# A change to a kernel

A Trainium2 kernel in raw Bass. Each change is traced through the code before it is run; then its result is given, and at the end why.

## The inputs

The reference program's inputs, by name, type and shape:

~~~text
x: float32 [64, 64, 128]
ctx_1024: float32 [64, 64, 128]
mask_Bx1x1xS2_bk0: bool [64, 1, 1, 64]
L0_xattn_Wq: float32 [128, 128]
L0_xattn_bq: float32 [128]
L0_xattn_Wk: float32 [128, 128]
L0_xattn_bk: float32 [128]
L0_xattn_Wv: float32 [128, 128]
L0_xattn_bv: float32 [128]
L0_ffn_Wr: float32 [8, 128]
L0_ffn_Wg: float32 [8, 128, 128]
L0_ffn_Wu: float32 [8, 128, 128]
L0_ffn_Wd: float32 [8, 128, 128]
L0_ffn_Sg: float32 [128, 128]
L0_ffn_Su: float32 [128, 128]
L0_ffn_Sd: float32 [128, 128]
L1_xattn_Wq: float32 [128, 128]
L1_xattn_bq: float32 [128]
L1_xattn_Wk: float32 [128, 128]
L1_xattn_bk: float32 [128]
L1_xattn_Wv: float32 [128, 128]
L1_xattn_bv: float32 [128]
L1_xattn_Wo: float32 [128, 128]
L1_xattn_bo: float32 [128]
L1_xattn_m_k: float32 [1, 64, 128]
L1_xattn_m_v: float32 [1, 64, 128]
L1_ffn_Wqkv: float32 [384, 128]
L1_ffn_bqkv: float32 [384]
L1_ffn_Wo: float32 [128, 128]
L1_ffn_bo: float32 [128]
L1_ffn_g1: float32 [128]
L1_ffn_be1: float32 [128]
L1_ffn_g2: float32 [128]
L1_ffn_be2: float32 [128]
L1_ffn_Wg: float32 [8, 128]
L1_ffn_W1: float32 [8, 128, 512]
L1_ffn_b1: float32 [8, 512]
L1_ffn_W2: float32 [8, 512, 128]
L1_ffn_b2: float32 [8, 128]
~~~

## The kernel

This version passes the check below. Parts that the changes do not touch are left out, as marked.

~~~python
from contextlib import ExitStack
import numpy as np
import concourse.bass as bass
from concourse import mybir
ALU = mybir.AluOpType
ACT = mybir.ActivationFunctionType
AX = mybir.AxisListType
F32 = mybir.dt.float32
BF16 = mybir.dt.bfloat16
U8 = mybir.dt.uint8
P = 128
S = 64
B = 64
N = B * S
T = N // P
GT = 4
GW = GT * P
G = T // GT
EPS = 1e-5
H = 16
DK = P // H
M = 64
# ... lines 23 to 28 stand in the diff
C_BQ, C_BK, C_XBQ, C_XBK, C_MBQ, C_MBK, C_HEAD = range(7)
C_HEAD4 = C_HEAD + 16
NCOLS = C_HEAD4 + 4
def wait(eng, sem, value):
    if isinstance(value, int) and value <= 0:
        return
    eng.wait_ge(sem, value)
def program(nc, x, ctxT, maskrow, wA, wB, wC, memT, mem, wF, w1, w2, b1, b2, rows, cols, out):
    with ExitStack() as ctx:
        def sb(name, shape, dt=F32):
            return ctx.enter_context(nc.sbuf_tensor(name, shape, dt))
        def sem(name):
            return ctx.enter_context(nc.semaphore(name))
        def pair(name):
            return [sem(f"{name}{i}") for i in range(2)]
        bank = ctx.enter_context(nc.psum_tensor("bank", [P, 8, 512], F32))
        X = sb("X", [P, T, P])
        wA_s = sb("wA_s", [P, 3, P])
        rows_s = sb("rows_s", [P, NROWS, P])
        cols_s = sb("cols_s", [P, NCOLS])
        ident = sb("ident", [P, P])
        neghalf = sb("neghalf", [P, GT])
        st = sb("st", [P, 2, GT, 6])
        lsum = sb("lsum", [P, 2, GT, 2])
        ldif = sb("ldif", [P, 2, GT])
        mean = sb("mean", [P, 2, GT])
        ve = sb("ve", [P, 2, GT])
        rstd = sb("rstd", [P, 2, GT])
        xn = sb("xn", [P, 2, GT, P])
        xnT = sb("xnT", [P, 2, GW])
        ctxb = sb("ctxb", [P, 2, GW])
        qT = sb("qT", [P, 2, GW])
        kT = sb("kT", [P, 2, GW])
        vS = sb("vS", [P, 2, GT, P])
        mx = sb("mx", [P, 2, GT])
        ss = sb("ss", [P, 2, GT, S])
        pbd = sb("pbd", [P, 2, GT, P])
        pT = sb("pT", [P, 2, GT, P])
        rs = sb("rs", [P, 2, GT])
        ri = sb("ri", [P, 2, GT])
        NE = E + 1
        big = sb("big", [P, E * 4 * P])
# ... lines 71 to 74 left out
        desc = sb("desc", [P, GT, E])
        le = sb("le", [P, 2, GT, E])
        r8 = [sb(f"r8{i}", [P, GT, E]) for i in range(4)]
        r1 = [sb(f"r1{i}", [P, GT]) for i in range(6)]
        comb = sb("comb", [P, 2, GT, E])
        th = sb("th", [P, 2, GW])
        ga = sb("ga", [P, 2, GW])
        hT = sb("hT", [P, 2, GW])
# ... lines 83 to 94 left out
        csub = sb("csub", [P, 2, 4, P])
# ... lines 96 to 102 left out
        x3 = nc.dram_tensor("x3", (N, P), F32, kind="Internal").ap()
        x3_t = x3.rearrange("(t p) d -> p t d", p=P)
        wF_s = sb("wF_s", [P, 4 * P + E])
        at = [0]
        def part(shape):
            n = int(np.prod(shape))
            v = arena[:, at[0]:at[0] + n]
            at[0] += n
            names = "abcd"[:len(shape)]
            return v.rearrange(f"p ({' '.join(names)}) -> p {' '.join(names)}", **dict(zip(names, shape)))
        xg = part([2, GT, P])
        dbq = sb("dbq", [P, 4])
        q4 = part([2, H4, GW])
        v4 = sb("v4", [P, 2, GT, H4 * (D4 + 1)])
        dmx = sb("dmx", [P, 2, 8])
        dsub = part([2, 8, S])
# ... lines 119 to 132 stand in the diff
        id_zero, id_ready, const_ready = sem("id_zero"), sem("id_ready"), sem("const_ready")
# ... lines 134 to 147 stand in the diff
            for part in ahead:
                part(0, 0, 0)
            def call(g, par, half, half1, last=False):
                def nxt(k):
                    if not last:
                        ahead[k](g + 1, 1 - par, half1)
                main(g, par, half, nxt)
            call(0, 0, 0, 0)
            with eng.Fori(0, (G - 2) // 2) as i:
# ... lines 157 to 205 stand in the diff
                i = nc.tensor.transpose(bank[:, 0, t * P:(t + 1) * P], xn[:, par, t, :], ident[:])
            i.then_inc(n["tr"], 1)
        block = ctx.enter_context(nc.Block())
        @block.sync
        def _(sp):
# ... lines 211 to 213 left out
            def a_load(g, par, half):
# ... lines 215 to 217 left out
                sp.dma_start(ctxb[:, par, :], ctxT[:, bass.ds(g * GW, GW)]).then_inc(a["ctx"][par], 16)
            steps(sp, [a_load], lambda g, par, half, nxt: nxt(0))
            sp.dma_start(wB_s[:], wB).then_inc(wB_in, 16)
            sp.dma_start(wC_s[:], wC.rearrange("p (i d) -> p i d", i=4)).then_inc(wC_in, 16)
# ... lines 222 to 227 stand in the diff
                sp.dma_start(ctxb[:, par, :], ctxT[:, bass.ds(g * GW, GW)]).then_inc(c["ctx"][par], 16)
            def c_store(g, par, half, nxt):
                nxt(0)
                sp.wait_ge(c["xo"], g + 1)
# ... lines 232 to 239 stand in the diff
            def rows_of(dram, g, n):
# ... lines 241 to 259 stand in the diff
        @block.gpsimd
        def _(pool):
            nc.gpsimd.memset(ident[:], 0.0).then_inc(id_zero, 1)
            pool.wait_ge(id_zero, 1)
            nc.gpsimd.affine_select(out=ident[:], in_=ident[:], compare_op=ALU.not_equal, fill=1.0, base=0,
                                    pattern=[[-1, P]], channel_multiplier=1).then_inc(id_ready, 1)
            nc.gpsimd.memset(neghalf[:], -0.5).then_inc(const_ready, 1)
            nc.gpsimd.memset(pbd[:], 0.0).then_inc(const_ready, 1)
# ... lines 268 to 273 stand in the diff
            pool.wait_ge(const_ready, 3)
            for n in (a, b, c):
                steps(pool, [lambda g, par, half: pool_rstd(pool, n, g, par)], lambda g, par, half, nxt: nxt(0))
            pool.wait_ge(c["s"], 16 * G)
            nc.gpsimd.memset(dP[:], 0.0).then_inc(d["const"], 1)
# ... lines 279 to 293 stand in the diff
                dve.wait_ge(a["x"][par], 16 * (half + 1))
                layer_norm_rows(dve, a, g, par)
# ... lines 296 to 300 left out
            def a_main(g, par, half, nxt):
                dve.wait_ge(a["s"], g + 1)
                s = bank[:, 4, 0:GT * S].rearrange("p (t k) -> p t k", t=GT)
                nc.vector.tensor_reduce(mx[:, par, :], s, AX.X, ALU.max).then_inc(a["mx"], 1)
                dve.wait_ge(a["mx"], g + 1)
                wait(dve, a["exp"], g - 1)
                nc.vector.tensor_tensor(ss[:, par], s, mx[:, par, :].unsqueeze(2).to_broadcast([P, GT, S]),
# ... lines 308 to 318 stand in the diff
                    i = nc.vector.scalar_tensor_tensor(xt, bank[:, 6, t * P:(t + 1) * P], ri[:, par, t:t + 1], xt,
                                                       ALU.mult, ALU.add)
                i.then_inc(a["xo"], 1)
# ... lines 322 to 326 left out
            def b_logits(g, par, half):
                lg = bank[:, 1, 0:GT * E].rearrange("p (t e) -> p t e", t=GT)
                dve.wait_ge(b["logit"], g + 1)
                nc.vector.tensor_reduce(r1[0][:], lg, AX.X, ALU.max).then_inc(b["lmax"], 1)
# ... lines 331 to 336 left out
                def then(i):
                    step[0] += 1
                    i.then_inc(b["route"], 1)
                    dve.wait_ge(b["route"], ROUTE * g + step[0])
# ... lines 341 to 363 left out
                nc.vector.scalar_tensor_tensor(rest, one2, 0.5, e8, ALU.mult, ALU.mult).then_inc(b["route"], 1)
                dve.wait_ge(b["route"], ROUTE * g + ROUTE)
                nc.vector.tensor_tensor(comb[:, par], rest, spread(r), ALU.mult).then_inc(b["comb"], 1)
# ... lines 367 to 376 left out
                        nc.vector.scalar_tensor_tensor(xt, o, 0.5, xt, ALU.mult, ALU.add).then_inc(b["acc"], 1)
# ... lines 378 to 421 left out
                def part(g, par, half):
                    dve.wait_ge(c["qT"], g + 1)
                    wait(dve, c["s"], 16 * (g - 1))
                    for h in range(8 * k, 8 * k + 8):
                        i = nc.vector.tensor_scalar(qx[:, par, :, h * S:(h + 1) * S],
                                                    qT[:, par, :].rearrange("p (b s) -> p b s", b=NB),
                                                    cols_s[:, C_HEAD + h:C_HEAD + h + 1], None, ALU.mult)
                    if k:
                        i.then_inc(c["qx"], 1)
                return part
            def c_value(k):
                def part(g, par, half):
                    dve.wait_ge(c["v"], 2 * g + k + 1)
                    wait(dve, c["pv"], 16 * (g - 1))
                    nb = NB // 2
                    v = v1[0:S, par, k * nb:(k + 1) * nb, :].rearrange("p b (h d) -> p b h d", h=H)
                    bias = rows_s[0:S, R_XBV, :].rearrange("p (h d) -> p h d", h=H).unsqueeze(1)
                    for n in range(nb):
                        i = nc.vector.tensor_tensor(
                            v[:, n, :, 0:DK], bank[0:S, 0, n * P:(n + 1) * P].rearrange("p (h d) -> p h d", h=H),
                            rows_s[0:S, R_XBV, :].rearrange("p (h d) -> p h d", h=H), ALU.add)
                    i.then_inc(c["vS"], 1)
# ... lines 444 to 468 left out
                    nc.vector.tensor_reduce(cmx[:, j % 2, :], s, AX.X, ALU.max).then_inc(c["mx"], 1)
# ... lines 470 to 497 left out
            def d_value(g, par, half):
                dve.wait_ge(d["v"], g + 1)
                wait(dve, d["pv"], 4 * (g - 1))
                bias = rows_s[:, R_QKVBV, :].rearrange("p (h d) -> p h d", h=H4)
                for t in range(GT):
                    i = nc.vector.tensor_tensor(
# ... lines 504 to 509 stand in the diff
                    dve.wait_ge(d["s"], 2 * g + m + 1)
                    nc.vector.tensor_reduce(dmx[:, m, :], s, AX.X, ALU.max).then_inc(d["mx"], 1)
                    dve.wait_ge(d["mx"], 2 * g + m + 1)
                    wait(dve, d["exp"], 2 * g + m - 1)
# ... lines 514 to 519 stand in the diff
                    nc.vector.reciprocal(drv[:, m].rearrange("p (h t) -> p h t", h=2), o[:, :, :, D4]).then_inc(d["rv"], 1)
                    dve.wait_ge(d["rv"], 2 * g + m + 1)
                    wait(dve, d["otr"], g)
                    for h in range(2):
                        i = nc.vector.tensor_tensor(
                            dOa[:, :, (2 * m + h) * D4:(2 * m + h + 1) * D4], o[:, h, :, 0:D4],
# ... lines 526 to 586 stand in the diff
                act.wait_ge(a["tr"], g + 1)
                wait(act, a["q"], g - 1)
                nc.scalar.copy(xnT[:, par, :], bank[:, 0, :]).then_inc(a["xnT"], 1)
                act.wait_ge(a["k"], g + 1)
                nc.scalar.activation(kT[:, par, :], bank[:, 2, :], ACT.Identity,
                                     bias=cols_s[:, C_BK:C_BK + 1]).then_inc(a["kT"], 1)
            def a_qT(g, par, half):
                act.wait_ge(a["q"], g + 1)
                nc.scalar.activation(qT[:, par, :], bank[:, 1, :], ACT.Identity,
                                     bias=cols_s[:, C_BQ:C_BQ + 1]).then_inc(a["qT"], 1)
# ... lines 597 to 683 left out
            def d_qT(g, par, half):
# ... lines 685 to 688 left out
                                             scale=cols_s[:, C_HEAD4 + h:C_HEAD4 + h + 1])
                i.then_inc(d["qT"], 1)
# ... lines 691 to 696 stand in the diff
                    wait(act, d["ptr"], 4 * (g - 1) + 2 * m + 2)
                    for n in range(2):
                        h = slice(n * S, (n + 1) * S)
# ... lines 700 to 705 stand in the diff
                    wait(act, d["pv"], w - 1)
                    nc.scalar.copy(cPT[:, h % 2, :], bank[:, 6 + h % 2, :]).then_inc(d["pT"], 1)
# ... lines 708 to 710 left out
                wait(act, d["wo"], g)
                nc.scalar.copy(cOT[:], bank[:, 2, :]).then_inc(d["oT"], 1)
                nxt(1)
            nc.scalar.activation(dbq[:], cols_s[:, C_HEAD4:C_HEAD4 + 4], ACT.Copy,
# ... lines 715 to 742 stand in the diff
                pe.wait_ge(a["xn"], g + 1)
                wait(pe, a["xnT"], g)
                transpose_xn(pe, a, g, par)
                pe.wait_ge(a["ctx"][par], 16 * (half + 1))
# ... lines 747 to 798 left out
                def down(u):
                    w, pu = NE * g + u, (par + u) % 2
                    pe.wait_ge(b["h"], w + 1)
                    wait(pe, b["acc"], w - 1)
                    for t in range(GT):
                        i = nc.tensor.matmul(bank[:, 6 + pu, t * P:(t + 1) * P], hT[:, pu, t * P:(t + 1) * P],
                                             wdown[:, u, :], start=True, stop=True)
                    i.then_inc(b["down"], 1)
# ... lines 807 to 839 left out
                def part(g, par, half):
                    pe.wait_ge(c["kT"], g + 1)
                    if k:
                        pe.wait_ge(c["vS"], 2 * g + 1)
                    for n in range(NB // 2):
                        m = (k * NB // 2 + n) * S
                        i = nc.tensor.matmul(bank[0:S, 0, n * P:(n + 1) * P], ctxb[:, par, m:m + S], wC_s[:, 2, :],
                                             start=True, stop=True)
                    i.then_inc(c["v"], 1)
# ... lines 849 to 948 left out
            def d_turn(g, par, half):
# ... lines 950 to 955 left out
                nc.tensor.matmul(bank[:, 0, :], wF_s[:, P:2 * P], xnT[:, par, :], start=True, stop=True).then_inc(d["k"], 1)
            def d_v(g, par, half):
                pe.wait_ge(d["qT"], g + 1)
                for t in range(GT):
# ... lines 960 to 965 stand in the diff
                for m in range(2):
                    for h in range(2):
                        for t in range(GT):
                            for n in range(2):
                                k = (2 * t + n) * S
                                i = nc.tensor.matmul(
# ... lines 972 to 982 stand in the diff
                                             v4[:, par, t, h * (D4 + 1):(h + 1) * (D4 + 1)], start=True, stop=True)
                    i.then_inc(d["pv"], 1)
# ... lines 985 to 1002 left out
                for t in range(GT):
                    i = nc.tensor.matmul(bank[:, 3, t * P:(t + 1) * P], cOT[:, t * P:(t + 1) * P], wF_s[:, 3 * P:4 * P],
                                         start=True, stop=True)
# ... lines 1006 to 1064 stand in the diff
    a = {k: np.asarray(v) for k, v in inputs.items()}
    cat = lambda parts: np.ascontiguousarray(np.concatenate([p.reshape(P, -1) for p in parts], axis=1))
    bqkv = a["L1_ffn_bqkv"].reshape(3, P)
    arrays = {
# ... lines 1069 to 1075 left out
        "memT": np.ascontiguousarray(a["L1_xattn_m_k"][0].T),
        "mem": np.ascontiguousarray(a["L1_xattn_m_v"][0]),
# ... lines 1078 to 1084 stand in the diff
            a["L1_ffn_be1"], a["L1_ffn_g2"], a["L1_ffn_be2"]]).reshape(1, -1), (P, NROWS * P))),
        "cols": np.ascontiguousarray(np.stack([a["L0_xattn_bq"], a["L0_xattn_bk"], a["L1_xattn_bq"],
# ... lines 1087 to 1099 left out
~~~

## The check

Each version is built for the chip and then run in the instruction-level simulator with its race detector on. The run must end, and the outputs must be finite and agree with the reference within bounds. A version can fail by a data race, a semaphore race, a deadlock, NaN or inf, wrong values, a read of memory that it has not written, or a refusal by the build. The simulator fills memory that was never written with NaN and refuses most reads of bytes that still belong to an earlier tile. The race detector takes semaphore waits and drains, with what follows from them, as order. Queue order serves between TensorE's matmuls and transposes, except in the row-tile case below; on another engine it does not order a compute instruction's write after an earlier compute instruction's read, whatever the distance. It also counts as data races, when nothing orders them, two engines on one PSUM bank and 32-partition quadrant, reads included; two matmuls from different row tiles of one tiling mode into one bank and quadrant; and two Pool instructions in which different Q7 cores both read or both write the same 16 partitions, the cores being counted from each operand's start partition. A wait on an engine's compute instruction covers its earlier compute instructions. Most reads of SBUF or PSUM bytes last written under another tensor's name are refused, padding included.

## Change 1, to the kernel above

~~~diff
--- before.py
+++ after.py
@@ -23,6 +23,7 @@
 VW = DK + 1
 NEG = -1e30
 E = 8
+NT = T + E
 WQ, WK, WV = range(3)
 R_BV, R_XBV, R_XBO, R_QKVBV, R_BO, R_G1, R_BE1, R_G2, R_BE2 = range(9)
 NROWS = 9
@@ -119,14 +120,37 @@
         dP = part([16, P])
         drv = sb("drv", [P, 2, 8])
         dOa = sb("dOa", [P, GT, P])
-        z = sb("z", [P, GT, P])
+        z = ss[:].rearrange("p i t k -> p (i t k)").rearrange("p (t d) -> p t d", t=GT)
         ys = xg
-        mT = sb("mT", [P, GW])
-        b1_s = sb("b1_s", [P, 4 * E])
-        b2_s = sb("b2_s", [P, P])
+        yT = ga[:, 1, :]
+        mall = sb("mall", [P, T, E])
+        xs = nc.dram_tensor("xs", (NT * P, P), F32, kind="Internal").ap()
+        os = nc.dram_tensor("os", (NT * P, P), F32, kind="Internal").ap()
+        b1_s = part([E * 4 * P])
+        b2_s = hT[:].rearrange("p i w -> p (i w)")
+        before = sb("before", [P, P])
+        ones = sb("ones", [P, 2 * P])
+        zero = sb("zero", [P, P])
+        starts_i = sb("starts_i", [P, T], mybir.dt.int32)
+        starts = sb("starts", [P, T])
+        tiles_i = sb("tiles_i", [P, NT], mybir.dt.int32)
+        tiles = sb("tiles", [P, NT])
+        flat = csub[:].rearrange("p i u k -> p (i u k)")
+        cum, cumx, pos = [flat[:, i * E * T:(i + 1) * E * T].rearrange("p (e t) -> p e t", e=E) for i in range(3)]
+        big8 = th[:, 0, 0:NT * E].rearrange("p (j e) -> p j e", e=E)
+        n8 = [sb(f"n8{i}", [P, E]) for i in range(5)]
+        slotf = sb("slotf", [P, T])
+        slot = sb("slot", [P, T], mybir.dt.uint32)
+        tef = sb("tef", [P, NT])
+        te = sb("te", [P, NT], mybir.dt.int32)
+        xe = [xn[:, i, 0, :] for i in range(2)]
+        xeT = [xnT[:, i, 0:P] for i in range(2)]
+        he = [q4[:, i, 0, :] for i in range(2)]
+        heT = [q4[:, i, 1, :] for i in range(2)]
+        oe = [xn[:, i, 1, :] for i in range(2)]
         w1_s = big
         w2_s = part([E * 4 * P])
-        h4 = q4
+        og = big[:].rearrange("p (t d) -> p t d", t=T)
         yo = vS
         xr = pbd
         w_in = sem("w_in")
@@ -134,14 +158,20 @@
         def sems(prefix, names, **more):
             return {n: sem(f"{prefix}_{n}") for n in names.split()} | more
         wB_in, wC_in = sem("wB_in"), sem("wC_in")
-        LN = "bn ln rstd xn tr xnT "
-        a = sems("a", LN + "q k v qT kT vS s mx sub exp sum ri ptr pT o xo", x=pair("a_x"), ctx=pair("a_ctx"))
-        b = sems("b", LN + "logit lmax lsub lexp route comb gate up tanh act h down acc")
+        stats, scales = sem("stats"), sem("scales")
+        LN = "xn tr xnT "
+        a = sems("a", LN + "q k v qT kT vS s mx sub exp ri ptr pT o xo", ln=stats, rstd=scales, past=0,
+                 x=pair("a_x"), ctx=pair("a_ctx"))
+        b = sems("b", LN + "logit lmax lsub lexp route comb gate up tanh act h down acc", ln=stats, rstd=scales, past=G)
         c = sems("c", LN + "q k v mask qT kT vS s mx sub exp ptr pT pv oc bt rv on otr oT wo xa xo const memrow qx",
-                 ctx=pair("c_ctx"))
-        d = sems("d", LN + "q k v qT kT vS s mx sub exp ptr pT pv rv on otr oT wo z zb lg normed const bq", x=pair("d_x"))
-        dn = sems("dn", LN)
-        e = sems("e", LN + "ys logit route mtr mT bias yb up h down acc lg normed y", out=pair("e_out"), x=pair("e_x"))
+                 ln=stats, rstd=scales, past=2 * G, ctx=pair("c_ctx"))
+        d = sems("d", "ln rstd xnT q k v qT kT vS s mx sub exp ptr pT pv rv on otr oT wo z lg normed const bq ytr yT logit route ycopy",
+                 past=0, x=pair("d_x"))
+        dn = sems("dn", "ln rstd xn tr", past=0)
+        m = sems("m", "tr xT h hb htr hT up o", x=pair("m_x"), out=pair("m_out"))
+        r_step, r_sums, slots_ready = sem("r_step"), sem("r_sums"), sem("slots_ready")
+        xs_zero, xs_in, io_ready = sem("xs_zero"), sem("xs_in"), sem("io_ready")
+        e = sems("e", "add lg normed y", ln=stats, rstd=scales, past=3 * G, x=pair("e_x"), out=pair("e_out"), rows=pair("e_rows"))
         x3_out, wF_in = sem("x3_out"), sem("wF_in")
         x_t = x.rearrange("(t p) d -> p t d", p=P)
         def steps(eng, ahead, main):
@@ -157,49 +187,51 @@
                 call(2 * i + 1, 1, i, i + 1)
                 call(2 * i + 2, 0, i + 1, i + 1)
             call(G - 1, 1, (G - 1) // 2, None, last=True)
-        def layer_norm_stats(dve, done, g, par):
+        def tile_steps(eng, step):
+            for j in range(2):
+                step(j, j, 0, NT - j)
+            with eng.Fori(1, NT // 2 - 1) as i:
+                for j in range(2):
+                    step(2 * i + j, j, i, 3)
+            for j in range(NT - 2, NT):
+                step(j, j % 2, j // 2, NT - j)
+        def layer_norm_stats(dve, n, g, par, src):
+            def then(i, k):
+                i.then_inc(n["ln"], 1)
+                dve.wait_ge(n["ln"], 5 * (g + n["past"]) + k)
+            for t in range(GT):
+                i = nc.vector.bn_stats(st[:, par, t, :], src(t))
+            then(i, 1)
             even, odd = st[:, par, :, 1:3], st[:, par, :, 4:6]
             nc.vector.tensor_tensor(lsum[:, par], even, odd, ALU.add)
-            nc.vector.tensor_tensor(ldif[:, par], even[:, :, 0], odd[:, :, 0], ALU.subtract).then_inc(done, 1)
-            dve.wait_ge(done, 4 * g + 1)
+            then(nc.vector.tensor_tensor(ldif[:, par], even[:, :, 0], odd[:, :, 0], ALU.subtract), 2)
             nc.vector.tensor_scalar(mean[:, par], lsum[:, par, :, 0], 0.5, None, ALU.mult)
-            nc.vector.tensor_tensor(ldif[:, par], ldif[:, par], ldif[:, par], ALU.mult).then_inc(done, 1)
-            dve.wait_ge(done, 4 * g + 2)
-            nc.vector.scalar_tensor_tensor(ve[:, par], ldif[:, par], P / 4.0, lsum[:, par, :, 1],
-                                           ALU.mult, ALU.add).then_inc(done, 1)
-            dve.wait_ge(done, 4 * g + 3)
-            nc.vector.tensor_scalar(ve[:, par], ve[:, par], 1.0 / P, EPS, ALU.mult, ALU.add).then_inc(done, 1)
+            then(nc.vector.tensor_tensor(ldif[:, par], ldif[:, par], ldif[:, par], ALU.mult), 3)
+            then(nc.vector.scalar_tensor_tensor(ve[:, par], ldif[:, par], P / 4.0, lsum[:, par, :, 1],
+                                                ALU.mult, ALU.add), 4)
+            nc.vector.tensor_scalar(ve[:, par], ve[:, par], 1.0 / P, EPS, ALU.mult, ALU.add).then_inc(n["ln"], 1)
+            dve.wait_ge(n["rstd"], g + n["past"] + 1)
         def layer_norm_rows(dve, n, g, par, src=lambda g, t: X[:, g * GT + t, :]):
-            for t in range(GT):
-                i = nc.vector.bn_stats(st[:, par, t, :], src(g, t))
-            i.then_inc(n["bn"], 1)
-            dve.wait_ge(n["bn"], g + 1)
-            layer_norm_stats(dve, n["ln"], g, par)
-            dve.wait_ge(n["rstd"], g + 1)
+            layer_norm_stats(dve, n, g, par, lambda t: src(g, t))
             wait(dve, n["tr"], g - 1)
             for t in range(GT):
                 i = nc.vector.tensor_scalar(xn[:, par, t, :], src(g, t), mean[:, par, t:t + 1],
                                             rstd[:, par, t:t + 1], ALU.subtract, ALU.mult)
             i.then_inc(n["xn"], 1)
         def layer_norm_affine(dve, n, g, par, src, out_rows, r_gain, r_bias):
-            for t in range(GT):
-                i = nc.vector.bn_stats(st[:, par, t, :], src(t))
-            i.then_inc(n["bn"], 1)
-            dve.wait_ge(n["bn"], g + 1)
-            layer_norm_stats(dve, n["ln"], g, par)
-            dve.wait_ge(n["rstd"], g + 1)
+            layer_norm_stats(dve, n, g, par, src)
             for t in range(GT):
                 i = nc.vector.tensor_scalar(xn[:, par, t, :], src(t), mean[:, par, t:t + 1],
                                             rstd[:, par, t:t + 1], ALU.subtract, ALU.mult)
-            i.then_inc(n["xn"], 1)
-            dve.wait_ge(n["xn"], g + 1)
+            i.then_inc(n["lg"], 1)
+            dve.wait_ge(n["lg"], 2 * g + 1)
             nc.vector.tensor_tensor(xn[:, par], xn[:, par], rows_s[:, r_gain:r_gain + 1, :].to_broadcast([P, GT, P]),
                                     ALU.mult).then_inc(n["lg"], 1)
-            dve.wait_ge(n["lg"], g + 1)
+            dve.wait_ge(n["lg"], 2 * g + 2)
             nc.vector.tensor_tensor(out_rows, xn[:, par], rows_s[:, r_bias:r_bias + 1, :].to_broadcast([P, GT, P]),
                                     ALU.add).then_inc(n["normed"], 1)
         def pool_rstd(pool, n, g, par):
-            pool.wait_ge(n["ln"], 4 * (g + 1))
+            pool.wait_ge(n["ln"], 5 * (g + n["past"] + 1))
             nc.gpsimd.tensor_tensor(rstd[:, par, :], ve[:, par, :], neghalf[:], ALU.pow).then_inc(n["rstd"], 1)
         def transpose_xn(pe, n, g, par):
             for t in range(GT):
@@ -222,6 +254,9 @@
             sp.dma_start(memT_s[:], memT).then_inc(wC_in, 16)
             sp.dma_start(mem_s[M:P, :], mem).then_inc(wC_in, 16)
             sp.dma_start(maskb[:], bass.AP(maskrow.tensor, 0, [[0, P], [1, N]])).then_inc(wC_in, 16)
+            sp.wait_ge(const_ready, 3)
+            sp.dma_start(xs.rearrange("(j p) d -> p j d", p=P),
+                         zero[:].unsqueeze(1).to_broadcast([P, NT, P])).then_inc(xs_zero, 16)
             sp.wait_ge(a["o"], G)
             def c_load(g, par, half):
                 wait(sp, c["v"], 2 * g - 2)
@@ -232,8 +267,8 @@
                 sp.dma_start(x3_t[:, bass.ds(g * GT, GT), :], X[:, bass.ds(g * GT, GT), :]).then_inc(x3_out, 16)
             steps(sp, [c_load], c_store)
             sp.dma_start(wF_s[:], wF).then_inc(wF_in, 16)
-            sp.dma_start(b1_s[:], b1).then_inc(wF_in, 16)
-            sp.dma_start(b2_s[0:E, :], b2).then_inc(wF_in, 16)
+            sp.dma_start(b1_s, bass.AP(b1.tensor, 0, [[0, P], [1, 4 * E * P]])).then_inc(wF_in, 16)
+            sp.dma_start(b2_s, bass.AP(b2.tensor, 0, [[0, P], [1, E * P]])).then_inc(wF_in, 16)
             sp.dma_start(w1_s[:], w1).then_inc(wF_in, 16)
             sp.dma_start(w2_s[:], w2).then_inc(wF_in, 16)
             sp.wait_ge(x3_out, 16 * G)
@@ -241,19 +276,34 @@
                 return dram.rearrange("(b g t n) d -> n b g t d", b=B, g=G, n=2)[n][:, bass.ds(g, 1)].rearrange(
                     "b g t d -> b (g t) d")
             def d_load(g, par, half):
-                wait(sp, d["z"], g - 1)
+                wait(sp, d["ytr"], g - 1)
+                wait(sp, d["ycopy"], g - 1)
                 for n in range(2):
                     sp.dma_start(xg[n * S:(n + 1) * S, par], rows_of(x3, g, n)).then_inc(d["x"][par], 16)
             steps(sp, [d_load], lambda g, par, half, nxt: nxt(0))
+            def m_load(j, par, half):
+                wait(sp, m["tr"], j - 1)
+                sp.dma_start(xe[par], xs[bass.ds(j * P, P), :]).then_inc(m["x"][par], 16)
+            def m_store(j, par, half):
+                sp.wait_ge(m["o"], j + 1)
+                sp.dma_start(os[bass.ds(j * P, P), :], oe[par]).then_inc(m["out"][par], 16)
+            def m_step(j, par, half, left):
+                if left > 2:
+                    m_load(j + 2, par, half + 1)
+                m_store(j, par, half)
+            sp.wait_ge(xs_in, 16 * T)
+            m_load(0, 0, 0)
+            m_load(1, 1, 0)
+            tile_steps(sp, m_step)
+            def e_load(g, par, half):
+                wait(sp, e["y"], g - 1)
+                for n in range(2):
+                    sp.dma_start(xr[n * S:(n + 1) * S, par], rows_of(x3, g, n)).then_inc(e["x"][par], 16)
             def e_store(g, par, half, nxt):
                 nxt(0)
                 sp.wait_ge(e["y"], g + 1)
                 for n in range(2):
                     sp.dma_start(rows_of(out, g, n), yo[n * S:(n + 1) * S, par]).then_inc(e["out"][par], 16)
-            def e_load(g, par, half):
-                wait(sp, e["y"], g - 1)
-                for n in range(2):
-                    sp.dma_start(xr[n * S:(n + 1) * S, par], rows_of(x3, g, n)).then_inc(e["x"][par], 16)
             steps(sp, [e_load], e_store)
             for par in range(2):
                 sp.wait_ge(e["out"][par], 16 * G)
@@ -268,6 +318,16 @@
             for k in range(E):
                 i = nc.gpsimd.memset(desc[:, :, k:k + 1], float(E - k))
             i.then_inc(const_ready, 1)
+            nc.gpsimd.memset(zero[:], 0.0)
+            nc.gpsimd.memset(ones[:], 1.0).then_inc(io_ready, 1)
+            pool.wait_ge(io_ready, 1)
+            nc.gpsimd.affine_select(out=before[:], in_=ones[:, 0:P], compare_op=ALU.is_gt, fill=0.0, base=0,
+                                    pattern=[[1, P]], channel_multiplier=-1)
+            nc.gpsimd.iota(starts_i[:], pattern=[[P, T]], base=0, channel_multiplier=0)
+            nc.gpsimd.iota(tiles_i[:], pattern=[[1, NT]], base=0, channel_multiplier=0).then_inc(io_ready, 1)
+            pool.wait_ge(io_ready, 2)
+            nc.gpsimd.tensor_copy(starts[:], starts_i[:])
+            nc.gpsimd.tensor_copy(tiles[:], tiles_i[:]).then_inc(io_ready, 1)
             nc.gpsimd.memset(onesb[:], 1.0)
             nc.gpsimd.memset(v1[:], 1.0).then_inc(c["const"], 1)
             nc.gpsimd.memset(v4[:], 1.0).then_inc(d["const"], 1)
@@ -279,15 +339,27 @@
             def d_rstd(g, par, half, nxt):
                 nxt(0)
                 pool_rstd(pool, d, g, par)
+                pool.wait_ge(d["normed"], g + 1)
+                nc.gpsimd.tensor_copy(X[:, bass.ds(g * GT, GT), :], ys[:, par]).then_inc(d["ycopy"], 1)
             steps(pool, [lambda g, par, half: pool_rstd(pool, dn, g, par)], d_rstd)
-            def e_copy(g, par, half):
-                pool.wait_ge(d["normed"], g + 1)
-                wait(pool, e["tr"], g - 1)
-                nc.gpsimd.tensor_copy(ys[:, par], X[:, bass.ds(g * GT, GT), :]).then_inc(e["ys"], 1)
-            def e_rstd(g, par, half, nxt):
-                nxt(0)
-                pool_rstd(pool, e, g, par)
-            steps(pool, [e_copy], e_rstd)
+            pool.wait_ge(slots_ready, 1)
+            pool.wait_ge(xs_zero, 16)
+            pool.wait_ge(d["ycopy"], G)
+            for t in range(T):
+                pool.indirect_dma_start(xs, bass.IndirectOffsetOnAxis(ap=slot[:, t:t + 1], axis=0),
+                                        X[:, t, :], None).then_inc(xs_in, 16)
+            for par in range(2):
+                pool.wait_ge(m["out"][par], 16 * (NT // 2))
+            for g in range(G):
+                if g >= 2:
+                    pool.wait_ge(e["rows"][g % 2], 16 * GT * (g // 2))
+                for t in range(g * GT, (g + 1) * GT):
+                    pool.indirect_dma_start(og[:, t, :], None, os,
+                                            bass.IndirectOffsetOnAxis(ap=slot[:, t:t + 1], axis=0)
+                                            ).then_inc(e["rows"][g % 2], 16)
+                if g:
+                    pool_rstd(pool, e, g - 1, (g - 1) % 2)
+            pool_rstd(pool, e, G - 1, 1)
         @block.vector
         def _(dve):
             def a_norm(g, par, half):
@@ -308,11 +380,11 @@
                                         ALU.subtract).then_inc(a["sub"], 1)
                 nxt(0)
                 dve.wait_ge(a["exp"], g + 1)
-                nc.vector.tensor_reduce(rs[:, par, :], pbd[:, par], AX.X, ALU.add).then_inc(a["sum"], 1)
-                dve.wait_ge(a["sum"], g + 1)
+                nc.vector.tensor_reduce(rs[:, par, :], pbd[:, par], AX.X, ALU.add).then_inc(a["ri"], 1)
+                dve.wait_ge(a["ri"], 2 * g + 1)
                 nc.vector.reciprocal(ri[:, par, :], rs[:, par, :]).then_inc(a["ri"], 1)
                 nxt(1)
-                dve.wait_ge(a["ri"], g + 1)
+                dve.wait_ge(a["ri"], 2 * g + 2)
                 dve.wait_ge(a["o"], g + 1)
                 for t in range(GT):
                     xt = X[:, g * GT + t, :]
@@ -504,6 +576,22 @@
                         v4[:, par, t, :].rearrange("p (h d) -> p h d", h=H4)[:, :, 0:D4],
                         bank[:, 1, t * P:(t + 1) * P].rearrange("p (h d) -> p h d", h=H4), bias, ALU.add)
                 i.then_inc(d["vS"], 1)
+            def d_route(g):
+                lg = bank[:, 3, 0:GT * E].rearrange("p (t e) -> p t e", t=GT)
+                key = r8[0][:]
+                dve.wait_ge(d["logit"], g + 1)
+                nc.vector.tensor_reduce(r1[0][:], lg, AX.X, ALU.max).then_inc(d["route"], 1)
+                dve.wait_ge(d["route"], 5 * g + 1)
+                nc.vector.tensor_tensor(key, lg, r1[0][:].unsqueeze(2).to_broadcast([P, GT, E]),
+                                        ALU.is_equal).then_inc(d["route"], 1)
+                dve.wait_ge(d["route"], 5 * g + 2)
+                nc.vector.tensor_tensor(key, key, desc[:], ALU.mult).then_inc(d["route"], 1)
+                dve.wait_ge(d["route"], 5 * g + 3)
+                nc.vector.tensor_reduce(r1[1][:], key, AX.X, ALU.max).then_inc(d["route"], 1)
+                dve.wait_ge(d["route"], 5 * g + 4)
+                nc.vector.tensor_tensor(mall[:, bass.ds(g * GT, GT), :], key,
+                                        r1[1][:].unsqueeze(2).to_broadcast([P, GT, E]),
+                                        ALU.is_equal).then_inc(d["route"], 1)
             def d_main(g, par, half, nxt):
                 for m in range(2):
                     s = bank[:, 4 + m, :].rearrange("p (u k) -> p u k", k=S)
@@ -514,6 +602,8 @@
                     nc.vector.tensor_tensor(dsub[:, m], s, dmx[:, m, :].unsqueeze(2).to_broadcast([P, 8, S]),
                                             ALU.subtract).then_inc(d["sub"], 1)
                 nxt(0)
+                if not (isinstance(g, int) and g == 0):
+                    d_route(g - 1)
                 for m in range(2):
                     o = bank[:, 2 + m, 0:8 * (D4 + 1)].rearrange("p (h t d) -> p h t d", h=2, t=GT)
                     dve.wait_ge(d["pv"], 4 * g + 2 * m + 2)
@@ -526,61 +616,76 @@
                             drv[:, m, h * GT:(h + 1) * GT].unsqueeze(2).to_broadcast([P, GT, D4]), ALU.mult)
                     i.then_inc(d["on"], 1)
                 dve.wait_ge(d["wo"], g + 1)
-                nc.vector.tensor_tensor(z[:], xn[:, par], bank[:, 3, :].rearrange("p (t d) -> p t d", t=GT),
+                nc.vector.tensor_tensor(z, xn[:, par], bank[:, 3, :].rearrange("p (t d) -> p t d", t=GT),
                                         ALU.add).then_inc(d["z"], 1)
-                dve.wait_ge(d["z"], g + 1)
-                nc.vector.tensor_tensor(z[:], z[:], rows_s[:, R_BO:R_BO + 1, :].to_broadcast([P, GT, P]),
-                                        ALU.add).then_inc(d["zb"], 1)
-                dve.wait_ge(d["zb"], g + 1)
-                layer_norm_affine(dve, d, g, par, lambda t: z[:, t, :], X[:, bass.ds(g * GT, GT), :], R_G1, R_BE1)
+                dve.wait_ge(d["z"], 2 * g + 1)
+                nc.vector.tensor_tensor(z, z, rows_s[:, R_BO:R_BO + 1, :].to_broadcast([P, GT, P]),
+                                        ALU.add).then_inc(d["z"], 1)
+                dve.wait_ge(d["z"], 2 * g + 2)
+                layer_norm_affine(dve, d, g, par, lambda t: z[:, t, :], ys[:, par], R_G1, R_BE1)
                 nxt(1)
             steps(dve, [d_norm, d_value], d_main)
-            def e_logits(g, par, half):
-                lg = bank[:, 1, 0:GT * E].rearrange("p (t e) -> p t e", t=GT)
-                key = r8[0][:]
-                dve.wait_ge(e["logit"], g + 1)
-                wait(dve, e["acc"], E * (g - 1))
-                nc.vector.tensor_reduce(r1[0][:], lg, AX.X, ALU.max).then_inc(e["route"], 1)
-                dve.wait_ge(e["route"], 5 * g + 1)
-                nc.vector.tensor_tensor(key, lg, r1[0][:].unsqueeze(2).to_broadcast([P, GT, E]),
-                                        ALU.is_equal).then_inc(e["route"], 1)
-                dve.wait_ge(e["route"], 5 * g + 2)
-                nc.vector.tensor_tensor(key, key, desc[:], ALU.mult).then_inc(e["route"], 1)
-                dve.wait_ge(e["route"], 5 * g + 3)
-                nc.vector.tensor_reduce(r1[1][:], key, AX.X, ALU.max).then_inc(e["route"], 1)
-                dve.wait_ge(e["route"], 5 * g + 4)
-                nc.vector.tensor_tensor(le[:, par], key, r1[1][:].unsqueeze(2).to_broadcast([P, GT, E]),
-                                        ALU.is_equal).then_inc(e["route"], 1)
-            def e_bias(g, par, half):
-                y = X[:, bass.ds(g * GT, GT), :]
-                dve.wait_ge(e["bias"], g + 1)
-                dve.wait_ge(e["ys"], g + 1)
-                nc.vector.tensor_tensor(y, y, bank[:, 7, :].rearrange("p (t d) -> p t d", t=GT),
-                                        ALU.add).then_inc(e["yb"], 1)
+            d_route(G - 1)
+            count = [0]
+            def then(i):
+                count[0] += 1
+                i.then_inc(r_step, 1)
+                dve.wait_ge(r_step, count[0])
+            rank = bank[:, 0, 0:E * T].rearrange("p (e t) -> p e t", e=E)
+            total = bank[:, 1, 0:E * T]
+            has = mall[:].rearrange("p t e -> p e t")
+            n_e, used, upto, adjust, n_tmp = [v[:] for v in n8]
+            dve.wait_ge(r_sums, 2)
+            dve.wait_ge(io_ready, 3)
+            then(nc.vector.tensor_tensor_scan(cum[:].rearrange("p e t -> p (e t)"), ones[:, 0:E * T], total, 0.0,
+                                              ALU.mult, ALU.add))
+            then(nc.vector.tensor_tensor(cumx[:], cum[:], total.rearrange("p (e t) -> p e t", e=E), ALU.subtract))
+            then(nc.vector.tensor_tensor(n_e, cum[:, :, T - 1], cumx[:, :, 0], ALU.subtract))
+            then(nc.vector.tensor_tensor(pos[:], n_e.unsqueeze(2).to_broadcast([P, E, T]),
+                                         starts[:].unsqueeze(1).to_broadcast([P, E, T]), ALU.is_gt))
+            then(nc.vector.tensor_reduce(used, pos[:], AX.X, ALU.add))
+            then(nc.vector.tensor_tensor_scan(upto, ones[:, 0:E], used, 0.0, ALU.mult, ALU.add))
+            then(nc.vector.tensor_tensor(n_tmp, upto, used, ALU.subtract))
+            nc.vector.tensor_tensor(big8[:], upto.unsqueeze(1).to_broadcast([P, NT, E]),
+                                    tiles[:].unsqueeze(2).to_broadcast([P, NT, E]), ALU.is_le)
+            then(nc.vector.scalar_tensor_tensor(adjust, n_tmp, float(P), cumx[:, :, 0], ALU.mult, ALU.subtract))
+            nc.vector.tensor_reduce(tef[:], big8[:], AX.X, ALU.add)
+            then(nc.vector.tensor_tensor(pos[:], rank, cumx[:], ALU.add))
+            then(nc.vector.tensor_tensor(pos[:], pos[:], adjust.unsqueeze(2).to_broadcast([P, E, T]), ALU.add))
+            nc.vector.tensor_scalar(te[:], tef[:], float(E - 1), None, ALU.min)
+            then(nc.vector.tensor_tensor(pos[:], pos[:], has, ALU.mult))
+            then(nc.vector.tensor_reduce(slotf[:], pos[:].rearrange("p e t -> p t e"), AX.X, ALU.add))
+            nc.vector.tensor_copy(slot[:], slotf[:]).then_inc(slots_ready, 1)
+            dve.wait_ge(slots_ready, 1)
+            def m_hidden(j, par):
+                expert = dve.value_load(te[0:1, bass.ds(j, 1)], min_val=0, max_val=E - 1)
+                dve.wait_ge(m["h"], j + 1)
+                wait(dve, m["htr"], j - 1)
+                nc.vector.tensor_tensor(he[par], bank[:, 1 + par, :], b1_s[:, bass.ds(expert * 4 * P, 4 * P)],
+                                        ALU.add).then_inc(m["hb"], 1)
+            def m_output(j, par, half):
+                expert = dve.value_load(te[0:1, bass.ds(j, 1)], min_val=0, max_val=E - 1)
+                dve.wait_ge(m["up"], j + 1)
+                wait(dve, m["out"][par], 16 * half)
+                nc.vector.tensor_tensor(oe[par], bank[:, 5 + par, 0:P], b2_s[:, bass.ds(expert * P, P)],
+                                        ALU.add).then_inc(m["o"], 1)
+            def m_step(j, par, half, left):
+                if left > 1:
+                    m_hidden(j + 1, 1 - par)
+                m_output(j, par, half)
+            m_hidden(0, 0)
+            tile_steps(dve, m_step)
             def e_main(g, par, half, nxt):
-                for u in range(E):
-                    w = E * g + u
-                    if u == 0:
-                        dve.wait_ge(e["yb"], g + 1)
-                    dve.wait_ge(e["down"], w + 1)
-                    wait(dve, e["acc"], w)
-                    for t in range(GT):
-                        xt = X[:, g * GT + t, :]
-                        i = nc.vector.scalar_tensor_tensor(z[:, t, :] if u == E - 1 else xt,
-                                                           bank[:, 4 + u % 2, t * P:(t + 1) * P],
-                                                           le[:, par, t, u:u + 1], xt, ALU.mult, ALU.add)
-                    i.then_inc(e["acc"], 1)
-                    if u == 2:
-                        nxt(0)
-                    if u == 3:
-                        nxt(1)
-                dve.wait_ge(e["acc"], E * g + E)
-                wait(dve, e["out"][par], 32 * half)
+                dve.wait_ge(e["rows"][par], 16 * GT * (half + 1))
+                nc.vector.tensor_tensor(z, og[:, bass.ds(g * GT, GT), :], X[:, bass.ds(g * GT, GT), :],
+                                        ALU.add).then_inc(e["add"], 1)
+                dve.wait_ge(e["add"], g + 1)
                 layer_norm_affine(dve, e, g, par, lambda t: z[:, t, :], xn[:, par], R_G2, R_BE2)
                 dve.wait_ge(e["normed"], g + 1)
                 dve.wait_ge(e["x"][par], 32 * (half + 1))
+                wait(dve, e["out"][par], 32 * half)
                 nc.vector.tensor_tensor(yo[:, par], xn[:, par], xr[:, par], ALU.add).then_inc(e["y"], 1)
-            steps(dve, [e_logits, e_bias], e_main)
+            steps(dve, [], e_main)
         @block.scalar
         def _(act):
             def a_xT(g, par, half):
@@ -691,6 +796,10 @@
                 act.wait_ge(d["k"], g + 1)
                 nc.scalar.activation(kT[:, par, :], bank[:, 0, :], ACT.Identity,
                                      bias=cols_s[:, C_MBK:C_MBK + 1]).then_inc(d["kT"], 1)
+            def d_yT(g):
+                act.wait_ge(d["ytr"], g + 1)
+                wait(act, d["logit"], g)
+                nc.scalar.copy(yT, bank[:, 3, :]).then_inc(d["yT"], 1)
             def d_main(g, par, half, nxt):
                 for m in range(2):
                     act.wait_ge(d["sub"], 2 * g + m + 1)
@@ -700,6 +809,8 @@
                         i = nc.scalar.activation(dP[h, 8 * m:8 * m + 8, n * S:(n + 1) * S], dsub[h, m], ACT.Exp,
                                                  scale=D4 ** -0.5)
                     i.then_inc(d["exp"], 1)
+                if not (isinstance(g, int) and g == 0):
+                    d_yT(g - 1)
                 for h in range(H4):
                     w = 4 * g + h
                     act.wait_ge(d["ptr"], w + 1)
@@ -715,28 +826,20 @@
                                  scale=cols_s[:, C_MBQ:C_MBQ + 1]).then_inc(d["bq"], 1)
             act.wait_ge(d["bq"], 1)
             steps(act, [d_xT, d_qT], d_main)
-            def e_xT(g, par, half):
-                act.wait_ge(e["tr"], g + 1)
-                wait(act, e["up"], 4 * E * (g - 1))
-                nc.scalar.copy(xnT[:, par, :], bank[:, 0, :]).then_inc(e["xnT"], 1)
-            def e_mT(g, par, half):
-                act.wait_ge(e["mtr"], g + 1)
-                wait(act, e["bias"], g)
-                nc.scalar.copy(mT[0:E, :], bank[0:E, 0, :]).then_inc(e["mT"], 1)
-            def e_main(g, par, half, nxt):
-                for u in range(E):
-                    for k in range(4):
-                        w = 4 * (E * g + u) + k
-                        act.wait_ge(e["up"], w + 1)
-                        if k == 0:
-                            wait(act, e["down"], E * g + u - 1)
-                        nc.scalar.activation(h4[:, u % 2, k, :], bank[:, 2 + k % 2, :], ACT.Relu,
-                                             bias=b1_s[:, 4 * u + k:4 * u + k + 1]).then_inc(e["h"], 1)
-                    if u == 1:
-                        nxt(0)
-                    if u == 3:
-                        nxt(1)
-            steps(act, [e_xT, e_mT], e_main)
+            d_yT(G - 1)
+            def m_xT(j, par):
+                act.wait_ge(m["tr"], j + 1)
+                wait(act, m["h"], j - 1)
+                nc.scalar.copy(xeT[par], bank[:, 0, 0:P]).then_inc(m["xT"], 1)
+            def m_step(j, par, half, left):
+                act.wait_ge(m["htr"], j + 1)
+                wait(act, m["up"], j - 1)
+                nc.scalar.activation(heT[par], bank[:, 3 + par, :], ACT.Relu).then_inc(m["hT"], 1)
+                if left > 2:
+                    m_xT(j + 2, par)
+            m_xT(0, 0)
+            m_xT(1, 1)
+            tile_steps(act, m_step)
         @block.tensor
         def _(pe):
             def a_kv(g, par, half):
@@ -960,6 +1063,16 @@
                     i = nc.tensor.matmul(bank[:, 1, t * P:(t + 1) * P], xnT[:, par, t * P:(t + 1) * P],
                                          wF_s[:, 2 * P:3 * P], start=True, stop=True)
                 i.then_inc(d["v"], 1)
+            def d_router(g, par):
+                pe.wait_ge(d["normed"], g + 1)
+                for t in range(GT):
+                    i = nc.tensor.transpose(bank[:, 3, t * P:(t + 1) * P], ys[:, par, t, :], ident[:])
+                i.then_inc(d["ytr"], 1)
+                pe.wait_ge(d["yT"], g + 1)
+                for t in range(GT):
+                    i = nc.tensor.matmul(bank[:, 3, t * E:(t + 1) * E], yT[:, t * P:(t + 1) * P], wF_s[:, 4 * P:],
+                                         start=True, stop=True)
+                i.then_inc(d["logit"], 1)
             def d_main(g, par, half, nxt):
                 pe.wait_ge(d["kT"], g + 1)
                 wait(pe, d["sub"], 2 * g)
@@ -972,11 +1085,15 @@
                                     bank[n * S:(n + 1) * S, 4 + m, (h * GT + t) * S:(h * GT + t + 1) * S],
                                     q4[:, par, 2 * m + h, k:k + S], kT[:, par, k:k + S], start=True, stop=True)
                     i.then_inc(d["s"], 1)
+                if not (isinstance(g, int) and g == 0):
+                    d_router(g - 1, 1 - par)
                 def pv(h):
                     w = 4 * g + h
                     pe.wait_ge(d["pT"], w + 1)
                     pe.wait_ge(d["vS"], g + 1)
-                    wait(pe, d["z"], g)
+                    wait(pe, d["z"], 2 * g - 1)
+                    if h >= 2:
+                        wait(pe, d["route"], 5 * g - 3)
                     for t in range(GT):
                         k = (h % 2 * GT + t) * (D4 + 1)
                         i = nc.tensor.matmul(bank[:, 2 + h // 2, k:k + D4 + 1], cPT[:, h % 2, t * P:(t + 1) * P],
@@ -1006,59 +1123,45 @@
                 i.then_inc(d["wo"], 1)
                 nxt(1)
             steps(pe, [d_turn, d_v], d_main)
-            pe.wait_ge(d["z"], G)
-            def e_turn(g, par, half):
-                pe.wait_ge(e["ys"], g + 1)
-                wait(pe, e["mT"], g)
-                for t in range(GT):
-                    i = nc.tensor.transpose(bank[:, 0, t * P:(t + 1) * P], ys[:, par, t, :], ident[:])
-                i.then_inc(e["tr"], 1)
-            def e_router(g, par, half):
-                pe.wait_ge(e["xnT"], g + 1)
-                wait(pe, e["route"], 5 * g)
-                for t in range(GT):
-                    i = nc.tensor.matmul(bank[:, 1, t * E:(t + 1) * E], xnT[:, par, t * P:(t + 1) * P],
-                                         wF_s[:, 4 * P:], start=True, stop=True)
-                i.then_inc(e["logit"], 1)
-            def e_bias(g, par, half):
-                pe.wait_ge(e["route"], 5 * (g + 1))
-                for t in range(GT):
-                    i = nc.tensor.transpose(bank[0:E, 0, t * P:(t + 1) * P], le[:, par, t, :], ident[:])
-                i.then_inc(e["mtr"], 1)
-                pe.wait_ge(e["mT"], g + 1)
-                wait(pe, e["yb"], g)
-                for t in range(GT):
-                    i = nc.tensor.matmul(bank[:, 7, t * P:(t + 1) * P], mT[0:E, t * P:(t + 1) * P], b2_s[0:E, :],
-                                         start=True, stop=True)
-                i.then_inc(e["bias"], 1)
-            def e_main(g, par, half, nxt):
-                def down(u):
-                    w = E * g + u
-                    pe.wait_ge(e["h"], 4 * (w + 1))
-                    wait(pe, e["acc"], w - 1)
-                    for t in range(GT):
-                        for k in range(4):
-                            i = nc.tensor.matmul(bank[:, 4 + u % 2, t * P:(t + 1) * P],
-                                                 h4[:, u % 2, k, t * P:(t + 1) * P],
-                                                 w2_s[:, (4 * u + k) * P:(4 * u + k + 1) * P],
-                                                 start=(k == 0), stop=(k == 3))
-                    i.then_inc(e["down"], 1)
-                for u in range(E):
-                    for k in range(4):
-                        w = 4 * (E * g + u) + k
-                        wait(pe, e["h"], w - 1)
-                        nc.tensor.matmul(bank[:, 2 + k % 2, :], w1_s[:, (4 * u + k) * P:(4 * u + k + 1) * P],
-                                         xnT[:, par, :], start=True, stop=True).then_inc(e["up"], 1)
-                    if u:
-                        down(u - 1)
-                    if u == 1:
-                        nxt(0)
-                    if u == 2:
-                        nxt(1)
-                    if u == 3:
-                        nxt(2)
-                down(E - 1)
-            steps(pe, [e_turn, e_router, e_bias], e_main)
+            d_router(G - 1, 1)
+            pe.wait_ge(d["route"], 5 * G)
+            pe.wait_ge(io_ready, 3)
+            has = mall[:].rearrange("p t e -> p e t")
+            for n, w in enumerate((before[:], ones[:, 0:P])):
+                nc.tensor.matmul(bank[:, n, 0:E * T], w, has, start=True, stop=True).then_inc(r_sums, 1)
+            pe.wait_ge(slots_ready, 1)
+            def m_turn(j, par, half):
+                pe.wait_ge(m["x"][par], 16 * (half + 1))
+                wait(pe, m["xT"], j)
+                nc.tensor.transpose(bank[:, 0, 0:P], xe[par], ident[:]).then_inc(m["tr"], 1)
+            def m_up(j, par):
+                expert = pe.value_load(te[0:1, bass.ds(j, 1)], min_val=0, max_val=E - 1)
+                pe.wait_ge(m["xT"], j + 1)
+                wait(pe, m["hb"], j - 1)
+                nc.tensor.matmul(bank[:, 1 + par, :], xeT[par], w1_s[:, bass.ds(expert * 4 * P, 4 * P)],
+                                 start=True, stop=True).then_inc(m["h"], 1)
+            def m_step(j, par, half, left):
+                pe.wait_ge(m["hb"], j + 1)
+                wait(pe, m["hT"], j - 1)
+                for k in range(4):
+                    i = nc.tensor.transpose(bank[:, 3 + par, k * P:(k + 1) * P], he[par][:, k * P:(k + 1) * P],
+                                            ident[:])
+                i.then_inc(m["htr"], 1)
+                if left > 1:
+                    m_up(j + 1, 1 - par)
+                if left > 2:
+                    m_turn(j + 2, par, half + 1)
+                expert = pe.value_load(te[0:1, bass.ds(j, 1)], min_val=0, max_val=E - 1)
+                pe.wait_ge(m["hT"], j + 1)
+                wait(pe, m["o"], j - 1)
+                for k in range(4):
+                    i = nc.tensor.matmul(bank[:, 5 + par, 0:P], heT[par][:, k * P:(k + 1) * P],
+                                         w2_s[:, bass.ds((expert * 4 + k) * P, P)], start=(k == 0), stop=(k == 3))
+                i.then_inc(m["up"], 1)
+            m_turn(0, 0, 0)
+            m_turn(1, 1, 0)
+            m_up(0, 0)
+            tile_steps(pe, m_step)
 def kernel(**inputs):
     import concourse.bacc as bacc
     from concourse.bass_utils import run_bass_kernel_spmd
@@ -1078,7 +1181,7 @@
         "wF": cat([a["L1_ffn_Wqkv"].T, a["L1_ffn_Wo"].T, a["L1_ffn_Wg"].T]),
         "w1": cat([a["L1_ffn_W1"].transpose(1, 0, 2)]),
         "w2": cat([a["L1_ffn_W2"].reshape(E, 4, P, P).transpose(2, 0, 1, 3)]),
-        "b1": np.ascontiguousarray(a["L1_ffn_b1"].reshape(4 * E, P).T),
+        "b1": np.ascontiguousarray(a["L1_ffn_b1"]),
         "b2": np.ascontiguousarray(a["L1_ffn_b2"]),
         "rows": np.ascontiguousarray(np.broadcast_to(np.stack([
             a["L0_xattn_bv"], a["L1_xattn_bv"], a["L1_xattn_bo"], bqkv[2], a["L1_ffn_bo"], a["L1_ffn_g1"],
~~~

### Trace

1. The diff, hunk by hunk.
   - NT = T + E = 40.
   - Buffers: z moves into `ss`, yT into `ga`, b2_s into `hT`, b1_s into the arena, cum/cumx/pos into `csub`, big8 into `th`. xe/oe lie in `xn`, xeT in `xnT`, he/heT in q4, og in `big`. DRAM xs and os are new.
   - Semaphores: `stats`/`scales` are shared by a, b, c, e with an offset `past`; `bn`, a `sum`, d `zb` go.
   - `tile_steps` is new, and the norm is rewritten with five counts.
   - SP: zero fill of xs, broadcast b1/b2, new d_load waits, m loads and stores.
   - Pool: constants, iota, ycopy, scatter, gather.
   - DVE: two-count `a["ri"]`, d_route, slot arithmetic, expert stage, short e stage.
   - ACT: d_yT, m stage. PE: d_router, rank sums, m stage. Host: b1 layout.

2. Sizes. `ss` holds 2·4·64 = 512, and z needs 512. `hT` holds 1024 = E·P. `csub` holds 1024, and 3·256 = 768. big8 needs 320 of `th`'s 512. og needs 32·128 = 4096 = `big`. New tensors come to about 4.4 KB and removed ones to about 4.7 KB, so space does not grow. Semaphores named in the diff fall by a few.

3. Arena: xg 1024 + q4 4096 + dsub 1024 + dP 2048 + b1_s 4096 + w2_s 4096 = 16384 floats. Its declaration is left out. The printed qx indexing (2 × 8 × 16·64 = 16384 elements) would fit exactly if the arena overlays it, but that line is not shown and decides nothing here.

4. Shared `stats`: group g waits for 5(g+past)+1..4, and Pool for 5(g+past+1). With G = 8 the stages end at 40, 80, 120, 160. Only DVE increments it, in program order, and only Pool increments `scales`. d and dn have their own counters, because their norms interleave. mean, ldif and ve are each read after a wait. In the last pair the write to `ve` precedes `dve.wait_ge(n["rstd"], ...)`. No wait is ambiguous.

5. Does SP read `zero` before it is written? SP waits `const_ready` 3, yet `memset(zero[:], 0.0)` comes after the third increment. That wait alone does not cover it. But SP has first run a_load through group 7. ctxb has two slots, so a load at g ≥ 2 must follow PE's reads of the slot. The exact wait is left out. PE reads ctxb only after `pe.wait_ge(a["xn"], g + 1)`; DVE's xn follows `n["rstd"]`, and Pool's rstd comes after the memset of `zero` in Pool's order. A wait on an engine's compute instruction covers its earlier compute instructions. The chain orders the DMA, through that earlier slot reuse.

6. Pool constants: `ones` is waited for before affine_select; the iotas are followed by `io_ready` 2 and the copies by 3. The select keeps i − p > 0, so `before` gives a strict prefix count. DVE and PE both wait for 3.

7. Stage d, group 1. SP's d_load(2) waits ytr 1 and ycopy 1. Does that deadlock DVE, whose d_main(1) runs d_norm(2) before d_route(0)? PE issues S(1), then d_router(0), whose transposes need only normed 1 from d_main(0). Pool's copy of group 0 needs the same. So load 2 proceeds. The logits need yT, which ACT makes after exp(1), and that needs only sub(1). No cycle.

8. Bank 3 in d. Router transposes follow normed g, hence after the z read of the wo output. ACT reads, then the logit matmul waits yT. pv into bank 3 (h ≥ 2) waits route 5g−3 = 5(g−1)+2, the second of the two reads of lg. Bank 2 and 3 reuse waits z 2g−1, the first z add of group g−1. The last group is covered by `pe.wait_ge(d["route"], 5 * G)`.

9. ys. DVE overwrites xg[:, par] after its own norm reads, ordered via wo, which lies behind PE's xn wait. PE and Pool read it, and the reload waits for both. Pool writes X after `x3_out` 16·G, which gated d_load.

10. Slots. cum is an inclusive scan over (e, t), cumx exclusive; adjust = 128·(first tile) − cumx[e,0]; slot = 128·tile + offset + rank, unique. used counts starts below n_e, i.e. the ceiling. te counts upto ≤ j, capped at 7. At most 32 + 7 tiles are used, within 40. Each unsignalled instruction (big8, tef, te) is covered by the next `then`. Every DVE instruction has at most one PSUM tensor input, which the Trainium skill's PSUM page requires. Banks 0 and 1 are next written by PE after `slots_ready`.

11. Expert tiles. tile_steps: 0, 1; i = 1..18 gives 2..37; then 38, 39. At j = 37 left = 3 loads 39; at 38 left = 2 loads none.
    - Tile 2: load waits tr 1; xT waits h 1; up waits hb 1; he waits htr 1; transposes wait hT 1; heT waits up 1; output matmul waits o 1; oe waits out 16. Each equals release by tile 0.
    - Bank 0 is one slot: m_turn(j) waits xT j.
    - Order: PE issues up(j+1) and turn(j+2) before the output matmul of j; DVE does hidden(j+1) before output(j); ACT makes xT(j+1) in step j−1. PE's turn(j+2) needs load j+2, which follows store j−1, which needs o j, whose matmul is already done. No cycle.

12. Weights. w1 [in, e, hidden] with b1 as rows gives token-major h; transposed blocks k meet w2's [p, e, k, d] order. DVE's reads of b1_s and b2_s follow PE's results; PE's wait on wF_in is left out and its DMA count is still five.

13. DRAM. Scatter waits xs_zero, slots and ycopy G; SP waits xs_in 512. Gather waits 16·20 on each out semaphore, so every os row is written. og overwrites w1 after those waits, behind all up matmuls. Row waits are 64(half+1), and Pool waits for the earlier 64 before group g+2 adds to one counter.

14. Stage e. Pool issues rows 1, then rstd 0; DVE needs rows 0 and rstd 0. z is rewritten after the `lg` waits cover its reads. X arrives through ycopy, then rows. SP's final count is 4·2·16 = 128 = 16·G.

15. Removed semaphores `sum`, `zb`, d `tr` and `xn`: no printed line still names them, and left-out lines cannot be judged. `m` as a dictionary is shadowed only inside functions that loop over their own m.

16. Weighing: no printed line yields a fault. The riskiest access is the DMA out of `zero`, closed by the chain from ctxb reuse through `a["xn"]` and Pool's rstd. The remaining doubt is the arena's size and the dynamic-offset operands. The forecast is a pass.

Verdict before the run: it passes the check (chance of passing: 77 in 100).

### Result

The version passed the check.

## Why change 1 passed

A near version failed with a data race:

~~~text
PsumBankConflict: PSUM bank conflict (core 0): PE WRITE(bank) and the earlier DVE READ(bank) both use PSUM bank 3, partitions 0-31, and nothing orders them: the earlier instruction is DVE instruction #1615 and engine PE is only synchronized with DVE instructions through #1614.
Prior Instruction I-2977 : DVE TensorTensor wait:S[d_route]>=R[DVE_tmp_2974] out=[dt.float32@r80_set:[[32, 128], [1, 32]]] in=[dt.float32@bank_set+1536:[[4096, 128], [1, 32]], dt.float32@r10_set:[[4, 128], [1, 4], [0, 8]]] op=AluOpType.is_equal  update:S[d_route]++1
[cut]
~~~

From that version to this one:

~~~diff
--- before.py
+++ after.py
@@ -1094,5 +1094,5 @@
                     wait(pe, d["z"], 2 * g - 1)
                     if h >= 2:
-                        wait(pe, d["route"], 5 * g - 4)
+                        wait(pe, d["route"], 5 * g - 3)
                     for t in range(GT):
                         k = (h % 2 * GT + t) * (D4 + 1)
~~~

Bank 3 has several users in stage d, and two of them matter here. `d_router` puts the previous group's logits into bank 3, and `pv` with `h >= 2` then overwrites that bank. DVE reads the logits twice in `d_route`: the maximum takes `d["route"]` to 5(g−1)+1, and the `is_equal` to 5(g−1)+2. PE runs `d_router(g - 1, 1 - par)` before `pv`, so the overwrite must wait for the second count. `wait(pe, d["route"], 5 * g - 3)` does that, since 5g−3 = 5(g−1)+2. The three later routing steps read only SBUF, so `pv` need not wait for them.

The near version waited for 5g−4, the maximum alone. Its message names the unordered read: DVE instruction #1615, an `is_equal` whose input is `bank_set+1536`, which is 3·512 and so bank 3; PE was synchronized only through #1614, likely the `tensor_reduce`. The part of the message shown does not print which PE instruction writes; it is likely the first `pv` matmul with `h` = 2.

The deciding rule is the check's: two engines on one PSUM bank and quadrant need an order. The Trainium skill's PSUM page says the same of the hardware, which does not arbitrate such a collision. Neither version's run on a chip is shown (not run).

The trace in hindsight. The forecast was right. Step 8 decided it: it recounted 5g−3 as 5(g−1)+2 and matched it to the second read of `lg`.

Step 7 is false in "needs only sub(1)": exp(1) also waits `d["ptr"]` for 2 and 4, counts that group 0 supplies, so there is still no cycle. Step 15 is false in "only inside functions that loop over their own m": PE's `part` assigns `m = (k * NB // 2 + n) * S`, which is local and harmless.

Step 16 ranked `zero` above the bank 3 wait, the place that the near version broke. Steps 2 (no growth, given the arena), 3, 5, 9 (PE's wait in `d_turn`), 12 and 15 lean on left-out lines. The pass settles the doubts over the arena and the dynamic offsets for this check.

To carry over. When a change lets a matmul reuse a PSUM bank that another engine reads in several counted steps, find the last step that reads the bank itself and check that the wait reaches that count.
